# A change to a kernel

A Trainium2 kernel in raw Bass. Each change is traced through the code before it is run; then its result is given, and at the end why.

## The inputs

From the reference program:

~~~python
kernel_name = 'mk_xattn_ffn_d2_seqx_r4_48d137'
~~~

The reference program's inputs, by name, type and shape:

~~~text
x: float32 [32, 112, 256]
ctx_768: float32 [32, 375, 192]
L0_xattn_w_q: float32 [256, 256]
L0_xattn_b_q: float32 [256]
L0_xattn_w_k: float32 [192, 256]
L0_xattn_b_k: float32 [256]
L0_xattn_w_v: float32 [192, 256]
L0_xattn_b_v: float32 [256]
L0_xattn_w_o: float32 [256, 256]
L0_xattn_b_o: float32 [256]
L0_ffn_ln1_w: float32 [256]
L0_ffn_ln1_b: float32 [256]
L0_ffn_ln2_w: float32 [256]
L0_ffn_ln2_b: float32 [256]
L0_ffn_Wqkv: float32 [256, 768]
L0_ffn_bqkv: float32 [768]
L0_ffn_Wo: float32 [256, 256]
L0_ffn_bo: float32 [256]
L0_ffn_gate_W: float32 [256, 8]
L0_ffn_fc1_w: float32 [8, 1024, 256]
L0_ffn_fc1_b: float32 [8, 1024]
L0_ffn_fc2_w: float32 [8, 256, 1024]
L0_ffn_fc2_b: float32 [8, 256]
L1_xattn_Wq: float32 [256, 512]
L1_xattn_Wk: float32 [192, 512]
L1_xattn_Wv: float32 [192, 512]
L1_xattn_Wo: float32 [512, 256]
L1_xattn_bo: float32 [256]
L1_ffn_weight: float32 [256, 256]
L1_ffn_bias: float32 [256]
~~~

## The kernel

This version passes the check below. Parts that the changes do not touch are left out, as marked.

~~~python
from contextlib import ExitStack
import concourse.bass as bass
from concourse import mybir
F32 = mybir.dt.float32
F32R = mybir.dt.float32r
BF16 = mybir.dt.bfloat16
U32 = mybir.dt.uint32
ALU = mybir.AluOpType
ACT = mybir.ActivationFunctionType
AX = mybir.AxisListType.X
NB = 32
T = 112
D = 256
CTX = 375
CTXE = CTX + 1
KC = 125
# ... lines 17 to 20 left out
TILE = 128
# ... lines 22 to 27 left out
LENT = 8
RETURNS = 3
MX_MAX = 7.5
ROOM = 6 * 2 * HID
def wait(eng, sem, value):
    if isinstance(value, int) and value <= 0:
        return
    eng.wait_ge(sem, value)
def exists(b, n=NB):
    return not isinstance(b, int) or 0 <= b < n
def over_batches(eng, step, before=1, after=1, first=2, last=2):
# ... lines 39 to 45 left out
def over_tiles(eng, step, after=1):
# ... lines 47 to 54 left out
class Core:
    def __init__(self, nc, ctx, name, psum, units, keys, chunk, vdim):
        self.keys, self.chunk, self.chunks, self.vdim = keys, chunk, keys // chunk, vdim
        self.out = psum["out"]
        self.scores = [t[0:T, :, 0:keys] for t in psum["scores"]]
        self.score_sums = [t[0:T, :, 0:keys + 1] for t in psum["scores"]]
        self.turned = psum["turned"][0:chunk, :, 0:self.chunks * T]
# ... lines 62 to 71 stand in the diff
            of = terms(u, j)
            for i, (q, k) in enumerate(of):
                last = pe.matmul(self.score_sums[u % 2][:, j, :], q, k, start=i == 0, stop=i == len(of) - 1)
        last.then_inc(self.scores_ready, 1)
    def pe_turn(self, pe, u, ident):
        for j in range(2):
            for c in range(self.chunks):
                last = pe.transpose(self.turned[:, j, c * T:(c + 1) * T], self.probs[u][:, j, c * self.chunk:(c + 1) * self.chunk], ident[0:T, 0:T])
        last.then_inc(self.turned_ready, 1)
    def pe_values(self, pe, u, v):
        for c in range(self.chunks):
            for j in range(2):
                last = pe.matmul(self.out[self.vdim * j:self.vdim * (j + 1), u * T:(u + 1) * T], v(u, j, c), self.probsT[u][:, j, c, :],
                                 start=(c == 0), stop=(c == self.chunks - 1), tile_position=(0, self.vdim * j), skip_group_check=True)
# ... lines 86 to 98 stand in the diff
        for j in range(2):
            last = act.activation(self.probs[u][:, j, :], self.scores[u % 2][:, j, :], ACT.Exp,
                                  bias=self.negmax[:, u, j:j + 1], accum_out=self.sums[:, u, j:j + 1])
        last.then_inc(self.exp_ready, 1)
class Norm:
    def __init__(self, nc, ctx, name, consts):
        sb = lambda n, shape: ctx.enter_context(nc.sbuf_tensor(f"{name}_{n}", shape, F32))
        sem = lambda n: ctx.enter_context(nc.semaphore(f"{name}_{n}"))
# ... lines 107 to 112 left out
    def dve_moments(self, dve, n, rows):
        dve.memset(self.held[:, 0:1], 0.0)
        dve.bn_stats(self.stats[:, :], rows).then_inc(self.moments_ready, 1)
# ... lines 116 to 123 left out
    def dve_apply(self, dve, n, out, rows):
        dve.wait_ge(self.rstd_ready, 2 * n + 2)
        dve.wait_ge(self.moments_ready, 2 * n + 2)
        dve.tensor_scalar(out, rows, self.moments[:, 0:1], self.rstd[:, 1:2], ALU.subtract, ALU.mult)\
# ... lines 128 to 132 left out
        last = pe.matmul(dst, left, right, start=(i == 0), stop=(i == len(terms) - 1))
# ... lines 134 to 136 left out
def cross_first(nc, mem, ctx_t, w, residual):
    H, HD = 16, 16
    HALF = 2 * T
    with ExitStack() as ctx:
        first_sem = ctx.enter_context(nc.semaphore("a_first"))
        sb = lambda n, shape, dt=F32: ctx.enter_context(nc.sbuf_tensor(f"a_{n}", shape, dt))
        sem = lambda n: ctx.enter_context(nc.semaphore(f"a_{n}"))
        ident, psum = mem["ident"], mem["psum"]
        proj, outs, quad, plain = psum["proj"], psum["out"], psum["quad"], psum["turned"]
# ... lines 146 to 155 left out
        cT, cH, cL = ([sb(f"c{n}{i}", [CK, 2, CTXE], dt) for i in range(2)] for n, dt in (("T", F32), ("H", F32R), ("L", F32R)))
# ... lines 157 to 162 left out
        kT = sb("kT", [128, 2, CTXE])
        kH, kL = ([sb(f"k{n}{i}", [128, 2, CTXE], F32R) for i in range(2)] for n in "HL")
# ... lines 165 to 169 left out
        oT, oT2 = sb("oT", [128, 4, T]), sb("oT2", [128, 2, T])
        recip, on, o = sb("recip", [T, H]), sb("on", [T, D]), sb("o", [T, D])
# ... lines 172 to 176 left out
        xT_mm, xT_ready = sem("xT_mm"), sem("xT_ready")
# ... lines 178 to 180 left out
        v_mm, v_ready = sem("v_mm"), sem("v_ready")
        plain_ready, max_ready, shift_mm, shift_ready = sem("plain_ready"), sem("max_ready"), sem("shift_mm"), sem("shift_ready")
        scores_ready, exp_ready, values_ready = sem("scores_ready"), sem("exp_ready"), sem("values_ready")
        oT_ready, rows_mm, recip_ready, on_ready = sem("oT_ready"), sem("rows_mm"), sem("recip_ready"), sem("on_ready")
        oT2_mm, oT2_ready, op_mm, o_biased, x_ready = sem("oT2_mm"), sem("oT2_ready"), sem("op_mm"), sem("o_biased"), sem("x_ready")
        mem["spent"], mem["first_done"] = range(first_sem.num, x_ready.num + 1), o_biased
        mem["first_v"], mem["first_q"], mem["first_shift"], mem["first_max"], mem["first_xT"], mem["first_exp"] = \
            v_ready, q_whole, shift_ready, max_ready, xT_ready, exp_ready
        def emit(block):
            @block.sync
            def _(sp):
# ... lines 192 to 198 left out
                sp.dma_start(mem["ident"][:, :], w["ident"]).then_inc(weights_in, 16)
# ... lines 200 to 219 left out
            def _(pool):
# ... lines 221 to 237 left out
                def k_low(b, to, t):
                    pool.wait_ge(k_high, 2 * b + t + 1)
                    pool.tensor_tensor(kL[to][:, t, :], kT[:, t, :], kH[to][:, t, :], ALU.subtract).then_inc(k_ready, 1)
                def double_norm(b):
# ... lines 242 to 244 left out
                    pool.tensor_tensor(u_spread[:, :], var.to_broadcast([T, 2]), var_scale[:, :], ALU.mult).then_inc(u_step, 1)
# ... lines 246 to 248 left out
                    pool.tensor_tensor(row(rates, b), u_spread[:, :], mem["minus_half"][0:T, :].to_broadcast([T, 2]), ALU.pow).then_inc(u_step, 1)
                    pool.wait_ge(u_step, U_STEP * b + 3)
                    pool.tensor_tensor(row(shifts, b), u_minus[:, :].to_broadcast([T, 2]), row(rates, b), ALU.mult).then_inc(rates_ready, 1)
                def step(b, par):
# ... lines 253 to 255 left out
                    if exists(b - 1):
                        pool.wait_ge(o_biased, b)
                        x = row(residual, b - 1)
                        pool.tensor_tensor(x, x, o[:, :], ALU.add).then_inc(x_ready, 1)
# ... lines 260 to 280 left out
            def _(act):
                act.wait_ge(wk_in, 16)
                act.activation(wkH[:, :, :], wk[:, :, :], ACT.Copy).then_inc(w_high, 1)
                act.wait_ge(wv_in, 16)
                act.activation(wvH[:, :, :], wv[:, :, :], ACT.Copy).then_inc(w_high, 1)
                act.wait_ge(bk_in, 16)
                def k_copy(b, t):
                    act.wait_ge(k_mm, 2 * b + t + 1)
                    wait(act, k_ready, 2 * (b - 1) + t + 1)
                    act.activation(kT[:, t, :], proj[:, 0:CTXE], ACT.Identity, bias=bk[:, t:t + 1]).then_inc(k_whole, 1)
                def exp(b, i):
                    act.wait_ge(scores_ready, 3 * b + i + 1)
                    wait(act, values_ready, 2 * (b - 1) + (1 if i == 0 else 2))
                    act.activation(probsT[:, 2 * i:2 * i + 2, :, :].rearrange("p c r x -> p r c x"),
                                   quad[0:KC, :, 0:2 * HALF].rearrange("p r (c x) -> p r c x", c=2), ACT.Exp).then_inc(exp_ready, 1)
                def shift_copy(b, t):
                    act.wait_ge(shift_mm, 2 * b + t + 1)
                    act.activation(shift[:, t, :], plain[:, 0, 0:HALF], ACT.Copy).then_inc(shift_ready, 1)
# ... lines 299 to 332 left out
            def _(dve):
# ... lines 334 to 347 left out
                def maximum(b, at, t, e, half=None):
                    dve.wait_ge(plain_ready, 6 * b + at)
                    rows = negmax[:, t, e, :].rearrange("p (r c) -> p r c", c=32)
# ... lines 351 to 370 left out
                def step(b, par):
# ... lines 372 to 382 left out
                    if exists(b):
                        rows = outs[0:T, :].rearrange("p (h c) -> p h c", c=32)
# ... lines 385 to 427 left out
            def _(pe):
                pe.wait_ge(w_split, 1)
                def step(b, par):
# ... lines 431 to 435 left out
                    def v_product(c):
                        keys = slice(c * KC, (c + 1) * KC)
                        to = proj[0:KC, D:2 * D] if c == 1 else proj[0:KC, 0:D]
                        return chain(pe, to, [(cH[par][:, 0, keys], wvH[:, 0, :]), (cH[par][:, 0, keys], wvL[:, :]), (cL[par][:, 0, keys], wvH[:, 0, :]),
                                              (cH[par][:, 1, keys], wvH[:, 1, :]), (cL[par][:, 1, keys], wvH[:, 1, :])])
                    def plain_scores(of, t, e, half=None):
                        for r in range(4) if half is None else (2 * half, 2 * half + 1):
                            rows = slice(32 * r, 32 * r + 32)
                            to = quad[0:T, r, 0:CTXE] if half is None else plain[0:T, r % 2, 0:CTXE]
                            last = pe.matmul(to, qH[of][rows, t, e, :], kH[of][rows, t, :], start=True, stop=True)
                        last.then_inc(plain_ready, 1)
                    def scores(of, i):
                        for half in range(2):
                            t, c = divmod(2 * i + half, 3)
                            keys = slice(c * KC, (c + 1) * KC)
                            for term in range(4):
                                for r in range(4):
                                    rows = slice(32 * r, 32 * r + 32)
# ... lines 454 to 574 left out
def self_attention(nc, mem, w, residual):
    H, HD = 16, 16
    with ExitStack() as ctx:
        sb = lambda n, shape, dt=F32: ctx.enter_context(nc.sbuf_tensor(f"s_{n}", shape, dt))
        sem = lambda n: ctx.enter_context(nc.semaphore(f"s_{n}"))
        ident, psum = mem["ident"], mem["psum"]
        quad, pa, pb, pc, outs = psum["quad"], psum["proj"], psum["turned"][:, 0], psum["turned"][:, 1], psum["out"]
# ... lines 582 to 603 left out
        oT, oT2 = sb("oT", [128, 4, T]), sb("oT2", [128, 2, T])
        recip, on, o = sb("recip", [T, H]), sb("on", [T, D]), sb("o", [T, D])
# ... lines 606 to 614 left out
        before, ones = sb("before", [T, T], BF16), sb("ones", [T, T], BF16)
# ... lines 616 to 618 left out
        chosen, earlier = sb("chosen", [T, NE], BF16), sb("earlier", [T, NE], BF16)
# ... lines 620 to 627 left out
        v_mm, v_ready = sem("v_mm"), sem("v_ready")
        plain_mm, max_ready, shift_mm, shift_ready = sem("plain_mm"), sem("max_ready"), sem("shift_mm"), sem("shift_ready")
        scores_mm, exp_ready, values_mm = sem("scores_mm"), sem("exp_ready"), sem("values_mm")
        oT_ready, rows_mm, recip_ready, on_ready = sem("oT_ready"), sem("rows_mm"), sem("recip_ready"), sem("on_ready")
        oT2_mm, oT2_ready, op_mm, o_biased, o_added = sem("oT2_mm"), sem("oT2_ready"), sem("op_mm"), sem("o_biased"), sem("o_added")
        x_ready, n2_kept, n2_ready, nn_ready = sem("x_ready"), sem("n2_kept"), sem("n2_ready"), sem("nn_ready")
# ... lines 634 to 641 left out
            (before[:, :], w["before"]), (expert_no[:, :], w["expert_no"]), (tile_no[:, :], w["tile_no"]),
# ... lines 643 to 761 left out
        def emit(block):
# ... lines 763 to 892 left out
            def _(dve):
# ... lines 894 to 938 left out
                def step(b, par):
# ... lines 940 to 962 left out
                    if exists(b - 1):
                        rows = outs[0:T, :].rearrange("p (h c) -> p h c", c=32)
# ... lines 965 to 1161 left out
MX_LINKS = 12
WARM = 40
def experts(nc, mem, w, residual):
    with ExitStack() as ctx:
        sb = lambda n, shape: ctx.enter_context(nc.sbuf_tensor(f"e_{n}", shape, F32))
        sem = lambda n: ctx.enter_context(nc.semaphore(f"e_{n}"))
        psum, ident = mem["psum"], mem["ident"]
# ... lines 1169 to 1186 left out
        xT_mm, xT_ready = sem("xT_mm"), sem("xT_ready")
# ... lines 1188 to 1196 left out
        def emit(block):
# ... lines 1198 to 1271 left out
            def _(dve):
                dve.wait_ge(mem["routed"], 1)
                done = [0]
# ... lines 1275 to 1319 left out
            def _(pe):
# ... lines 1321 to 1324 left out
                def step(t, par):
# ... lines 1326 to 1336 left out
                    if exists(nxt, MOE_TILES):
                        pe.wait_ge(x_in[1 - par], 8 * (nxt + par + 1))
                        wait(pe, xT_ready, nxt)
# ... lines 1340 to 1342 left out
                    if exists(t - 1, MOE_TILES):
# ... lines 1344 to 1347 left out
                        for c in range(NCH):
                            rows, cols = slice(c * TILE, (c + 1) * TILE), slice(c * D, (c + 1) * D)
# ... lines 1350 to 1358 left out
def cross_last(nc, mem, ctx_t, w, residual, out):
    H, HD = 8, 64
    U = H // 2
    INNER = H * HD
    with ExitStack() as ctx:
        sb = lambda n, shape, dt=F32: ctx.enter_context(nc.sbuf_tensor(f"c_{n}", shape, dt))
        sem = lambda n: ctx.enter_context(nc.semaphore(f"c_{n}"))
        ident, psum = mem["ident"], mem["psum"]
        proj = psum["proj"]
# ... lines 1368 to 1370 left out
        cT, cH, cL = ([sb(f"c{n}{i}", [CK, 2, CTXE], dt) for i in range(2)] for n, dt in (("T", F32), ("H", F32R), ("L", F32R)))
# ... lines 1372 to 1378 left out
        core = Core(nc, ctx, "c", psum, U, CTX, KC, HD)
# ... lines 1380 to 1386 left out
        oT = sb("oT", [128, 4, T])
# ... lines 1388 to 1393 left out
        xT_mm, xT_ready = sem("xT_mm"), sem("xT_ready")
# ... lines 1395 to 1397 left out
        v_mm, v_ready = sem("v_mm"), sem("v_ready")
        o_ready, op_mm, xb_ready, x_ready = sem("o_ready"), sem("op_mm"), sem("xb_ready"), sem("x_ready")
        mx_step, xd_ready, xdT_mm, xdT_ready = sem("mx_step"), sem("xd_ready"), sem("xdT_mm"), sem("xdT_ready")
        f_mm, xf_ready, f_ready, f_out = sem("f_mm"), sem("xf_ready"), sem("f_ready"), [sem("f_out0"), sem("f_out1")]
        w_mm, w_out = sem("w_mm"), sem("w_out")
        wf_ps = psum["out"][:, :].rearrange("p (i o) -> p i o", i=2)
        CUT = (0, 3, 8, MX_LINKS)
# ... lines 1405 to 1419 left out
        def round_weights(act):
            act.wait_ge(wk_in, 16)
            act.activation(wkH[:, :, :], wk[:, :, :], ACT.Copy).then_inc(w_high, 1)
            act.wait_ge(wv_in, 16)
            act.activation(wvH[:, :, :], wv[:, :, :], ACT.Copy).then_inc(w_high, 1)
        mem["preload"], mem["round_weights"] = preload, round_weights
        def emit(block):
            @block.sync
            def _(sp):
                def step(b, par):
# ... lines 1430 to 1433 left out
                    if isinstance(b, int) and 0 <= b < RETURNS:
                        rows = slice(LENT + b * (NB - LENT) // RETURNS, LENT + (b + 1) * (NB - LENT) // RETURNS)
                        sp.dma_start(residual[0:T, rows, :], mem["kept_rows"][:, rows.start - LENT:rows.stop - LENT, :]).then_inc(mem["returned"], 16)
                    if exists(b - 3):
                        sp.wait_ge(f_ready, b - 2)
# ... lines 1439 to 1443 left out
            def _(pool):
# ... lines 1445 to 1472 left out
                for i in range(2):
                    last = pool.memset(cT[i][:, :, CTX:CTXE], 0.0)
# ... lines 1475 to 1492 left out
                def step(b, par):
# ... lines 1494 to 1503 left out
                    if exists(b):
                        pool.wait_ge(mixed, 2 * b + 2)
                        wait(pool, x_ready, b - 1)
                        pool.tensor_tensor(xb[par][:, :], row(residual, b), bo[0:T, :], ALU.add).then_inc(xb_ready, 1)
                    if exists(b - 1):
                        pool.wait_ge(x_ready, b)
                        wait(pool, f_ready, b - 2)
# ... lines 1511 to 1530 left out
            def _(act):
                act.wait_ge(gap, 1)
                act.activation(ratio[:, :], ratio[:, :], ACT.Exp).then_inc(ratioed, 1)
                def step(b, par):
                    if isinstance(b, int) and b == -2:
                        act.wait_ge(w_mm, 1)
                        act.activation(mem["wf_t"][:, :, :], wf_ps, ACT.Copy).then_inc(w_out, 1)
                    if exists(b - 1):
                        act.wait_ge(core.turned_ready, 4 * b - 2)
                        wait(act, core.values_ready, 4 * b - 6)
                        core.act_spread(act, 1)
                    if exists(b):
                        act.wait_ge(k_whole, 4 * b + 2)
                        wait(act, core.scores_ready, 4 * b - 5)
                        act.activation(kH[par][:, 3, :], kT[:, 3, :], ACT.Copy).then_inc(k_high, 1)
# ... lines 1546 to 1551 stand in the diff
                        wait(act, core.turned_ready, 4 * b - 2)
                        core.act_exp(act, 1)
                    if exists(b - 1):
                        act.wait_ge(core.turned_ready, 4 * b - 1)
                        wait(act, core.values_ready, 4 * b - 5)
                        core.act_spread(act, 2)
                    if exists(b + 1):
                        act.wait_ge(q_mm, b + 2)
                        wait(act, q_ready, b + 1)
                        act.activation(qT[:, :, :].rearrange("p k t -> p (k t)"), psum["quad"][:, 1, :][:, 0:4 * T], ACT.Copy, scale=HD ** -0.5).then_inc(q_whole, 1)
                    if exists(b - 1):
                        act.wait_ge(core.turned_ready, 4 * b)
                        wait(act, core.values_ready, 4 * b - 4)
                        core.act_spread(act, 3)
                    if exists(b + 1):
                        act.wait_ge(q_whole, b + 2)
                        wait(act, core.scores_ready, 4 * b)
                        act.activation(qH[1 - par][:, :, :], qT[:, :, :], ACT.Copy).then_inc(q_high, 1)
                    if exists(b):
                        act.wait_ge(core.max_ready, 4 * b + 3)
                        wait(act, core.turned_ready, 4 * b)
                        core.act_exp(act, 3)
                    if exists(b + 1):
                        act.wait_ge(k_mm, 4 * b + 5)
                        wait(act, k_ready, 4 * b + 1)
                        act.activation(kT[:, 0, :], psum["turned"][:, 1, :][:, 0:CTXE], ACT.Copy).then_inc(k_whole, 1)
                    if exists(b + 1):
                        act.wait_ge(k_whole, 4 * b + 5)
                        wait(act, core.scores_ready, 4 * b - 3)
                        act.activation(kH[1 - par][:, 0, :], kT[:, 0, :], ACT.Copy).then_inc(k_high, 1)
                    if exists(b + 1):
                        act.wait_ge(k_mm, 4 * b + 6)
                        wait(act, k_ready, 4 * b + 3)
                        act.activation(kT[:, 3, :], psum["turned"][:, 0, :][:, 0:CTXE], ACT.Copy).then_inc(k_whole, 1)
                    if exists(b):
                        act.wait_ge(core.max_ready, 4 * b + 4)
                        wait(act, core.turned_ready, 4 * b - 1)
                        core.act_exp(act, 2)
                    if exists(b + 1):
                        act.wait_ge(k_mm, 4 * b + 7)
                        wait(act, k_ready, 4 * b + 4)
                        act.activation(kT[:, 2, :], psum["quad"][:, 3, :][:, 0:CTXE], ACT.Copy).then_inc(k_whole, 1)
# ... lines 1594 to 1600 stand in the diff
                        act.activation(v[par][:, 2, :], proj[0:KC, 0:INNER], ACT.Copy).then_inc(v_ready, 1)
                    if exists(b + 1):
                        act.wait_ge(k_mm, 4 * b + 8)
                        wait(act, k_ready, 4 * b + 2)
                        act.activation(kT[:, 1, :], psum["quad"][:, 2, :][:, 0:CTXE], ACT.Copy).then_inc(k_whole, 1)
                    if exists(b):
                        act.wait_ge(core.turned_ready, 4 * b + 1)
                        wait(act, core.values_ready, 4 * b - 3)
                        core.act_spread(act, 0)
                    if exists(b + 1):
                        act.wait_ge(k_whole, 4 * b + 8)
                        wait(act, core.scores_ready, 4 * b - 2)
                        act.activation(kH[1 - par][:, 1, :], kT[:, 1, :], ACT.Copy).then_inc(k_high, 1)
                    if exists(b):
                        act.wait_ge(v_mm, 3 * b + 2)
                        wait(act, core.values_ready, 4 * b - 4)
                        act.activation(v[par][:, 0, :], psum["quad"][:, 0, :][0:KC, 0:INNER], ACT.Copy).then_inc(v_ready, 1)
                    if exists(b):
                        act.wait_ge(v_mm, 3 * b + 3)
                        wait(act, core.values_ready, 4 * b - 4)
                        act.activation(v[par][:, 1, :], psum["quad"][:, 1, :][0:KC, 0:INNER], ACT.Copy).then_inc(v_ready, 1)
                    if exists(b + 1):
                        act.wait_ge(k_whole, 4 * b + 7)
                        wait(act, core.scores_ready, 4 * b)
                        act.activation(kH[1 - par][:, 2, :], kT[:, 2, :], ACT.Copy).then_inc(k_high, 1)
                    if exists(b - 2):
                        act.wait_ge(xdT_mm, b - 1)
                        wait(act, f_mm, b - 2)
                        act.activation(xdT[:, :, :].rearrange("p k t -> p (k t)"), psum["quad"][:, 3, :][:, 0:2 * T], ACT.Copy).then_inc(xdT_ready, 1)
                    if exists(b + 2):
                        act.wait_ge(xT_mm, b + 3)
                        wait(act, q_mm, b + 2)
                        act.activation(xT[:, :, :].rearrange("p k t -> p (k t)"), proj[:, 0:2 * T], ACT.Copy).then_inc(xT_ready, 1)
                over_batches(act, step, 2, 2, 4, 2)
            @block.vector
            def _(dve):
# ... lines 1637 to 1640 left out
                dve.reciprocal(mem["gates"][0][:, :], denom[:, :]).then_inc(gated, 1)
                dve.wait_ge(gated, 2)
                dve.tensor_tensor(mem["gates"][1][:, :], mem["gates"][0][:, :], ratio[:, :], ALU.mult).then_inc(gated, 1)
                dve.wait_ge(gated, 3)
                dve.wait_ge(weights_in, 16 * len(loads))
                def mix(n, par):
# ... lines 1647 to 1649 left out
                    for s in range(TOP):
# ... lines 1651 to 1653 left out
                        dve.scalar_tensor_tensor(x, got[par][s][:, :], mem["gates"][s][:, bass.ds(n, 1)], x,
                                                 ALU.mult, ALU.add).then_inc(mixed, 1)
                def quantise(n, part):
                    done = [MX_LINKS * n + CUT[part]]
                    def link(instruction):
                        done[0] = done[0] + 1
                        instruction.then_inc(mx_step, 1)
                        dve.wait_ge(mx_step, done[0])
# ... lines 1662 to 1667 left out
                def step(b, par):
                    if exists(b + 1):
                        dve.wait_ge(core.scores_ready, 4 * b + 5)
                        core.dve_max(dve, 0)
# ... lines 1672 to 1680 stand in the diff
                        dve.wait_ge(xb_ready, b)
                        dve.tensor_tensor(row(residual, b - 1), proj[0:T, 0:D], xb[1 - par][:, :], ALU.add).then_inc(x_ready, 1)
# ... lines 1683 to 1691 stand in the diff
                        wait(dve, f_out[par], 8 * (b - 2 - (par)))
                        dve.tensor_tensor(fo[par][:, :], proj[0:T, D:2 * D], xf[par][:, :], ALU.add).then_inc(f_ready, 1)
                    if exists(b + 1):
                        dve.wait_ge(core.scores_ready, 4 * b + 7)
                        core.dve_max(dve, 3)
# ... lines 1697 to 1705 stand in the diff
                        norm_f.dve_apply(dve, b - 1, xq[:, :], row(residual, b - 1))
                        dve.wait_ge(norm_f.rows_ready, b)
# ... lines 1708 to 1713 stand in the diff
                        quantise(b - 1, 1)
                    if exists(b - 1):
                        quantise(b - 1, 2)
                    if exists(b + 4):
                        dve.wait_ge(mixed, 2 * b + 10)
# ... lines 1719 to 1725 stand in the diff
                pe.wait_ge(mem["last_y"], MOE_TILES)
                pe.wait_ge(mem["wf_ready"], 1)
                for i in range(2):
                    for o in range(2):
                        last = pe.transpose(wf_ps[:, i, o * 128:(o + 1) * 128], mem["wf"][:, o * D + i * 128:o * D + (i + 1) * 128], ident[:, :])
                last.then_inc(w_mm, 1)
                pe.wait_ge(k_split, 2)
                def k_product(to, of, tile):
                    cols = slice(tile * 128, (tile + 1) * 128)
                    chain(pe, to[:, 0:CTXE], [(wkH[:, 0, cols], cH[of][:, 0, :]), (wkH[:, 0, cols], cL[of][:, 0, :]), (wkL[:, cols], cH[of][:, 0, :]),
                                              (wkH[:, 1, cols], cH[of][:, 1, :]), (wkH[:, 1, cols], cL[of][:, 1, :])]).then_inc(k_mm, 1)
                def v_product(to, of, chunk):
                    keys = slice(chunk * KC, (chunk + 1) * KC)
                    chain(pe, to[0:KC, 0:INNER], [(cH[of][:, 0, keys], wvH[:, 0, :]), (cH[of][:, 0, keys], wvL[:, :]), (cL[of][:, 0, keys], wvH[:, 0, :]),
                                                  (cH[of][:, 1, keys], wvH[:, 1, :]), (cL[of][:, 1, keys], wvH[:, 1, :])]).then_inc(v_mm, 1)
                def q_product(to):
                    for t in range(4):
                        for k in range(2):
                            last = pe.matmul(to[:, t * T:(t + 1) * T], wq[:, k, t * 128:(t + 1) * 128], xT[:, k, :], start=(k == 0), stop=(k == 1))
                    last.then_inc(q_mm, 1)
                def scores(of, u):
                    def terms(u, j):
                        rows = slice(64 * j, 64 * j + 64)
                        return split_terms((qH[of][rows, u, :], qL[of][rows, u, :]), (kH[of][rows, u, :], kL[of][rows, u, :]))
# ... lines 1750 to 1752 left out
                def turn_rows(to, rows, done):
                    for k in range(2):
                        last = pe.transpose(to[:, k * T:(k + 1) * T], rows[:, k * 128:(k + 1) * 128], ident[0:T, 0:T])
                    last.then_inc(done, 1)
                def out_product(to):
                    for k in range(4):
                        last = pe.matmul(to[0:T, 0:D], oT[:, k, :], wo[:, k, :], start=(k == 0), stop=(k == 3))
                    last.then_inc(op_mm, 1)
                def last_product(to):
                    for k in range(2):
                        last = pe.matmul(to[0:T, D:2 * D], xdT[:, k, :], mem["wf_t"][:, k, :], start=(k == 0), stop=(k == 1))
                    last.then_inc(f_mm, 1)
                def step(b, par):
                    if exists(b - 3):
# ... lines 1767 to 1769 left out
                        elif exists(b - 1):
                            wait(pe, core.exp_ready, 4 * b - 1)
                        elif exists(b - 4):
                            wait(pe, xdT_ready, b - 3)
                        turn_rows(psum["quad"][:, 3, :], xd, xdT_mm)
                    if exists(b + 1):
                        pe.wait_ge(norm.rows_ready, b + 2)
                        if exists(b - 1):
                            wait(pe, v_ready, 3 * b - 2)
                        elif exists(b - 3) or exists(b - 4):
                            if exists(b - 3):
                                wait(pe, x_ready, b - 2)
                            if exists(b - 4):
                                wait(pe, f_ready, b - 3)
                        elif exists(b):
                            wait(pe, xT_ready, b + 1)
                        turn_rows(proj, xn, xT_mm)
                    if exists(b):
                        pe.wait_ge(q_ready, b + 1)
                        pe.wait_ge(k_ready, 4 * b + 1)
                        if exists(b - 1):
                            wait(pe, v_ready, 3 * b - 1)
                        if exists(b - 1):
                            wait(pe, v_ready, 3 * b)
# ... lines 1794 to 1796 left out
                    if exists(b):
# ... lines 1798 to 1801 left out
                        elif exists(b - 1):
                            wait(pe, core.exp_ready, 4 * b - 1)
# ... lines 1804 to 1808 left out
                    if exists(b - 2):
                        pe.wait_ge(o_ready, b - 1)
                        if exists(b + 1):
                            wait(pe, xT_ready, b + 2)
                        elif exists(b - 1):
                            wait(pe, v_ready, 3 * b - 2)
                        elif exists(b - 3) or exists(b - 4):
                            if exists(b - 3):
                                wait(pe, x_ready, b - 2)
                            if exists(b - 4):
                                wait(pe, f_ready, b - 3)
                        out_product(proj)
                    if exists(b - 3):
                        pe.wait_ge(xdT_ready, b - 2)
                        if exists(b + 1):
                            wait(pe, xT_ready, b + 2)
                        elif exists(b - 1):
                            wait(pe, v_ready, 3 * b - 2)
                        elif exists(b - 3) or exists(b - 4):
                            if exists(b - 3):
                                wait(pe, x_ready, b - 2)
                            if exists(b - 4):
# ... lines 1831 to 1837 stand in the diff
                            wait(pe, k_whole, 4 * b + 2)
                        elif exists(b - 2):
                            wait(pe, core.spread_act, 4 * b - 4)
                        if exists(b - 1):
# ... lines 1842 to 1846 left out
                        core.pe_turn(pe, 2, ident)
                    if exists(b + 1):
                        pe.wait_ge(xT_ready, b + 2)
                        if isinstance(b, int) and b + 1 == 0:
                            pe.wait_ge(weights_in, 16 * len(loads))
                        if exists(b):
                            wait(pe, core.exp_ready, 4 * b + 1)
                        elif exists(b - 1):
# ... lines 1855 to 1861 stand in the diff
                            wait(pe, k_whole, 4 * b + 2)
                        elif exists(b - 2):
                            wait(pe, core.spread_act, 4 * b - 4)
# ... lines 1865 to 1870 left out
                        core.pe_turn(pe, 3, ident)
                    if exists(b):
                        pe.wait_ge(q_ready, b + 1)
                        pe.wait_ge(k_ready, 4 * b + 3)
                        if exists(b):
                            wait(pe, core.exp_ready, 4 * b + 2)
                        elif exists(b - 1):
                            wait(pe, core.exp_ready, 4 * b - 1)
                        if exists(b):
                            wait(pe, core.exp_ready, 4 * b + 2)
# ... lines 1881 to 1883 left out
                    if exists(b):
                        pe.wait_ge(q_ready, b + 1)
                        pe.wait_ge(k_ready, 4 * b + 4)
                        if exists(b):
                            wait(pe, core.exp_ready, 4 * b + 1)
                        elif exists(b - 1):
                            wait(pe, v_ready, 3 * b - 1)
                        if exists(b + 1):
                            wait(pe, q_whole, b + 2)
                        elif exists(b):
                            wait(pe, core.exp_ready, 4 * b + 1)
                        elif exists(b - 1):
                            wait(pe, v_ready, 3 * b)
                        scores(par, 2)
# ... lines 1898 to 1904 stand in the diff
                    if exists(b - 1):
                        pe.wait_ge(core.spread_act, 4 * b - 2)
                        pe.wait_ge(v_ready, 3 * b)
                        core.pe_values(pe, 1, v_of(1 - par))
                    if exists(b - 1):
                        pe.wait_ge(core.spread_act, 4 * b - 1)
                        pe.wait_ge(v_ready, 3 * b)
                        core.pe_values(pe, 2, v_of(1 - par))
                    if exists(b - 1):
                        pe.wait_ge(core.spread_act, 4 * b)
                        pe.wait_ge(v_ready, 3 * b)
                        core.pe_values(pe, 3, v_of(1 - par))
                    if exists(b + 1):
                        pe.wait_ge(c_split, 2 * b + 4)
                        if exists(b - 1):
                            wait(pe, core.spread_act, 4 * b)
                        elif exists(b):
                            wait(pe, k_whole, 4 * b + 1)
                        k_product(psum["turned"][:, 1, :], 1 - par, 0)
                    if exists(b + 1):
# ... lines 1925 to 1929 left out
                        k_product(psum["turned"][:, 0, :], 1 - par, 3)
                    if exists(b):
# ... lines 1932 to 1934 left out
                        if exists(b - 2) or exists(b - 3):
                            if exists(b - 2):
                                wait(pe, x_ready, b - 1)
                            if exists(b - 3):
                                wait(pe, f_ready, b - 2)
                        elif exists(b - 2) or exists(b - 3):
                            if exists(b - 2):
                                wait(pe, x_ready, b - 1)
                            if exists(b - 3):
                                wait(pe, f_ready, b - 2)
                        elif exists(b + 1):
                            wait(pe, xT_ready, b + 2)
                        v_product(proj, par, 2)
                    if exists(b + 1):
                        pe.wait_ge(c_split, 2 * b + 4)
                        if exists(b):
                            wait(pe, core.exp_ready, 4 * b + 3)
                        elif exists(b - 3):
                            wait(pe, xdT_ready, b - 2)
                        k_product(psum["quad"][:, 3, :], 1 - par, 2)
                    if exists(b + 1):
                        pe.wait_ge(c_split, 2 * b + 4)
                        if exists(b):
# ... lines 1958 to 1964 stand in the diff
                            wait(pe, core.spread_act, 4 * b)
                        if exists(b + 1):
                            wait(pe, k_whole, 4 * b + 5)
                        elif exists(b - 1):
                            wait(pe, core.spread_act, 4 * b)
                        core.pe_turn(pe, 0, ident)
                    if exists(b):
                        pe.wait_ge(c_split, 2 * b + 2)
                        if exists(b):
                            wait(pe, core.exp_ready, 4 * b + 4)
                        elif exists(b - 1):
                            wait(pe, v_ready, 3 * b - 1)
                        v_product(psum["quad"][:, 0, :], par, 0)
                    if exists(b):
                        pe.wait_ge(c_split, 2 * b + 2)
                        if exists(b):
                            wait(pe, core.exp_ready, 4 * b + 4)
                        elif exists(b + 1):
                            wait(pe, q_whole, b + 2)
                        elif exists(b - 1):
# ... lines 1985 to 1991 stand in the diff
                            wait(pe, k_whole, 4 * b + 6)
                        elif exists(b - 1):
                            wait(pe, core.spread_act, 4 * b)
# ... lines 1995 to 2000 left out
                        core.pe_turn(pe, 1, ident)
                over_batches(pe, step, 1, 3, 6, 2)
    return emit
def program(nc, names, args, out):
    w = dict(zip(names, args))
    ctx_t = w["ctx_t"]
    with ExitStack() as ctx:
        sb = lambda n, shape, dt=F32: ctx.enter_context(nc.sbuf_tensor(n, shape, dt))
        sem = lambda n: ctx.enter_context(nc.semaphore(n))
        pb = lambda n, shape: ctx.enter_context(nc.psum_tensor(n, shape, F32))
        quad = pb("ps_quad", [128, 4, 512])
        mem = {
            "psum": {"quad": quad, "scores": [quad[:, 0:2, :], quad[:, 2:4, :]],
                     "turned": pb("ps_turned", [128, 2, 512]), "out": pb("ps_out", [128, 512]), "proj": pb("ps_proj", [128, 512])},
            "ident": sb("ident", [128, 128]), "minus_half": sb("minus_half", [128, 1]), "eps": sb("eps", [128, 1]), "qmask": sb("qmask", [128, 2]),
# ... lines 2016 to 2036 left out
        last = cross_last(nc, mem, ctx_t, w, residual, out)
# ... lines 2038 to 2040 left out
def kernel(**inputs):
# ... lines 2042 to 2060 left out
    a["ident"] = np.eye(128, dtype=np.float32)
# ... lines 2062 to 2079 left out
~~~

## The check

Each version is built for the chip and then run in the instruction-level simulator with its race detector on. The run must end, and the outputs must be finite and agree with the reference within bounds. A version can fail by a data race, a semaphore race, a deadlock, NaN or inf, wrong values, a read of memory that it has not written, or a refusal by the build. The simulator fills memory that was never written with NaN and refuses most reads of bytes that still belong to an earlier tile. The race detector takes semaphore waits and drains, with what follows from them, as order. Queue order serves between TensorE's matmuls and transposes, except in the row-tile case below; on another engine it does not order a compute instruction's write after an earlier compute instruction's read, whatever the distance. It also counts as data races, when nothing orders them, two engines on one PSUM bank and 32-partition quadrant, reads included; two matmuls from different row tiles of one tiling mode into one bank and quadrant; and two Pool instructions in which different Q7 cores both read or both write the same 16 partitions, the cores being counted from each operand's start partition. A wait on an engine's compute instruction covers its earlier compute instructions. Most reads of SBUF or PSUM bytes last written under another tensor's name are refused, padding included.

## Change 1, to the kernel above

~~~diff
--- before.py
+++ after.py
@@ -62,10 +62,13 @@
         sb = lambda n, shape: ctx.enter_context(nc.sbuf_tensor(f"{name}_{n}", shape, F32))
         sem = lambda n: ctx.enter_context(nc.semaphore(f"{name}_{n}"))
         self.negmax, self.sums, self.recip = (sb(n, [T, units, 2]) for n in ("negmax", "sums", "recip"))
+        self.share, self.units = sb("share", [T, units, 2, vdim]), units
+        self.shares = [psum["turned"][:, 0:2, CTXE:CTXE + T], psum["quad"][:, 2:4, CTXE:CTXE + T]]
         self.probs = [sb(f"probs{i}", [T, 2, keys]) for i in range(units)]
         self.probsT = [sb(f"probsT{i}", [chunk, 2, self.chunks, T]) for i in range(units)]
         self.scores_ready, self.max_ready, self.exp_ready = sem("scores_ready"), sem("max_ready"), sem("exp_ready")
-        self.recip_ready, self.probs_ready, self.turned_ready = sem("recip_ready"), sem("probs_ready"), sem("turned_ready")
+        self.recip_ready, self.share_ready, self.turned_ready = sem("recip_ready"), sem("share_ready"), sem("turned_ready")
+        self.share_mm, self.o_copied = sem("share_mm"), sem("o_copied")
         self.spread_act, self.values_ready = sem("spread_act"), sem("values_ready")
     def pe_scores(self, pe, u, terms):
         for j in range(2):
@@ -86,13 +89,20 @@
         last.then_inc(self.values_ready, 1)
     def dve_max(self, dve, u):
         dve.tensor_reduce(self.negmax[:, u, :], self.scores[u % 2], AX, ALU.max, negate=True).then_inc(self.max_ready, 1)
-    def dve_normalise(self, dve, u, done):
-        dve.reciprocal(self.recip[:, u, :], self.sums[:, u, :]).then_inc(self.recip_ready, 1)
+    def pe_share(self, pe, ident):
+        for u in range(self.units):
+            last = pe.transpose(self.shares[u // 2][:, u % 2, :], self.share[:, u, :, :].rearrange("p j d -> p (j d)"), ident[0:T, 0:T])
+        last.then_inc(self.share_mm, 1)
+    def dve_share(self, dve, done):
+        dve.reciprocal(self.recip[:, :, :], self.sums[:, :, :]).then_inc(self.recip_ready, 1)
         dve.wait_ge(self.recip_ready, done)
-        for j in range(2):
-            p = self.probs[u][:, j, :]
-            last = dve.tensor_scalar(p, p, self.recip[:, u, j:j + 1], None, ALU.mult)
-        last.then_inc(self.probs_ready, 1)
+        dve.tensor_copy(self.share[:, :, :, :], self.recip[:, :, :].unsqueeze(3).to_broadcast([T, self.units, 2, self.vdim]))\
+           .then_inc(self.share_ready, 1)
+    def dve_normalise(self, dve, oT):
+        for i in range(2):
+            rows = oT[:, 2 * i:2 * i + 2, :]
+            last = dve.tensor_tensor(rows, rows, self.shares[i], ALU.mult)
+        return last
     def act_spread(self, act, u):
         act.activation(self.probsT[u][:, :, :, :].rearrange("p h c t -> p h (c t)"), self.turned, ACT.Copy).then_inc(self.spread_act, 1)
     def act_exp(self, act, u):
@@ -1546,6 +1556,7 @@
                     if exists(b):
                         act.wait_ge(core.max_ready, 4 * b + 1)
                         wait(act, core.turned_ready, 4 * b - 3)
+                        wait(act, core.recip_ready, b)
                         core.act_exp(act, 0)
                     if exists(b):
                         act.wait_ge(core.max_ready, 4 * b + 2)
@@ -1594,7 +1605,7 @@
                     if exists(b - 1):
                         act.wait_ge(core.values_ready, 4 * b)
                         wait(act, op_mm, b - 1)
-                        act.activation(oT[:, :, :].rearrange("p k t -> p (k t)"), psum["out"][:, 0:4 * T], ACT.Copy).then_inc(o_ready, 1)
+                        act.activation(oT[:, :, :].rearrange("p k t -> p (k t)"), psum["out"][:, 0:4 * T], ACT.Copy).then_inc(core.o_copied, 1)
                     if exists(b):
                         act.wait_ge(v_mm, 3 * b + 1)
                         wait(act, core.values_ready, 4 * b - 4)
@@ -1672,9 +1683,6 @@
                     if exists(b + 1):
                         dve.wait_ge(core.scores_ready, 4 * b + 6)
                         core.dve_max(dve, 1)
-                    if exists(b):
-                        dve.wait_ge(core.exp_ready, 4 * b + 3)
-                        core.dve_normalise(dve, 3, 4 * b + 4)
                     if exists(b - 1):
                         dve.wait_ge(op_mm, b)
                         wait(dve, f_mm, b - 1)
@@ -1683,9 +1691,6 @@
                     if exists(b - 1):
                         dve.wait_ge(x_ready, b)
                         norm_f.dve_moments(dve, b - 1, row(residual, b - 1))
-                    if exists(b + 1):
-                        dve.wait_ge(core.exp_ready, 4 * b + 6)
-                        core.dve_normalise(dve, 1, 4 * b + 5)
                     if exists(b - 2):
                         dve.wait_ge(f_mm, b - 1)
                         dve.wait_ge(xf_ready, b - 1)
@@ -1697,9 +1702,6 @@
                     if exists(b + 1):
                         dve.wait_ge(core.scores_ready, 4 * b + 8)
                         core.dve_max(dve, 2)
-                    if exists(b + 1):
-                        dve.wait_ge(core.exp_ready, 4 * b + 5)
-                        core.dve_normalise(dve, 0, 4 * b + 6)
                     if exists(b + 4):
                         mix(b + 4, par)
                     if exists(b - 1):
@@ -1708,6 +1710,10 @@
                     if exists(b + 3):
                         wait(dve, xT_mm, b + 3)
                         norm.dve_apply(dve, b + 3, xn[:, :], row(residual, b + 3))
+                    if exists(b):
+                        dve.wait_ge(core.o_copied, b + 1)
+                        dve.wait_ge(core.share_mm, b + 1)
+                        core.dve_normalise(dve, oT).then_inc(o_ready, 1)
                     if exists(b - 1):
                         quantise(b - 1, 0)
                     if exists(b - 1):
@@ -1719,7 +1725,8 @@
                         norm.dve_moments(dve, b + 4, row(residual, b + 4))
                     if exists(b + 1):
                         dve.wait_ge(core.exp_ready, 4 * b + 8)
-                        core.dve_normalise(dve, 2, 4 * b + 7)
+                        wait(dve, core.share_mm, b + 1)
+                        core.dve_share(dve, b + 2)
                 over_batches(dve, step, 4, 2, 4, 4)
             @block.tensor
             def _(pe):
@@ -1831,7 +1838,7 @@
                                 wait(pe, f_ready, b - 3)
                         last_product(proj)
                     if exists(b - 1):
-                        pe.wait_ge(core.probs_ready, 4 * b - 1)
+                        pe.wait_ge(core.exp_ready, 4 * b)
                         if exists(b - 1):
                             wait(pe, core.spread_act, 4 * b - 2)
                         elif exists(b):
@@ -1855,7 +1862,10 @@
                             wait(pe, v_ready, 3 * b)
                         q_product(psum["quad"][:, 1, :])
                     if exists(b - 1):
-                        pe.wait_ge(core.probs_ready, 4 * b)
+                        pe.wait_ge(core.share_ready, b)
+                        wait(pe, o_ready, b - 1)
+                        core.pe_share(pe, ident)
+                        pe.wait_ge(core.exp_ready, 4 * b - 1)
                         if exists(b - 1):
                             wait(pe, core.spread_act, 4 * b - 1)
                         elif exists(b):
@@ -1898,7 +1908,7 @@
                     if exists(b - 1):
                         pe.wait_ge(core.spread_act, 4 * b - 3)
                         pe.wait_ge(v_ready, 3 * b)
-                        wait(pe, o_ready, b - 1)
+                        wait(pe, core.o_copied, b - 1)
                         if isinstance(b, int) and b == 1:
                             pe.wait_ge(w_out, 1)
                         core.pe_values(pe, 0, v_of(1 - par))
@@ -1958,7 +1968,7 @@
                             wait(pe, core.exp_ready, 4 * b + 3)
                         k_product(psum["quad"][:, 2, :], 1 - par, 1)
                     if exists(b):
-                        pe.wait_ge(core.probs_ready, 4 * b + 2)
+                        pe.wait_ge(core.exp_ready, 4 * b + 1)
                         if exists(b + 1):
                             wait(pe, k_whole, 4 * b + 6)
                         elif exists(b - 1):
@@ -1985,7 +1995,7 @@
                             wait(pe, v_ready, 3 * b)
                         v_product(psum["quad"][:, 1, :], par, 1)
                     if exists(b):
-                        pe.wait_ge(core.probs_ready, 4 * b + 1)
+                        pe.wait_ge(core.exp_ready, 4 * b + 2)
                         if exists(b):
                             wait(pe, core.spread_act, 4 * b + 1)
                         elif exists(b + 1):
~~~

### Trace

1. Hunks in order.
- `Core.__init__`: adds SBUF `share` [112, 4, 2, 64] and PSUM views `shares`: `turned[:, 0:2, 376:488]` and `quad[:, 2:4, 376:488]`. Replaces `probs_ready` by `share_ready`, and adds `share_mm` and `o_copied`.
- Methods: adds `pe_share` (4 transposes) and `dve_share` (reciprocal and broadcast copy); `dve_normalise` now multiplies `oT` by `shares`.
- ACT: exp 0 also waits `recip_ready >= b`; the `oT` copy increments `o_copied`.
- DVE: four old normalises go; one normalise after `norm.dve_apply` raises `o_ready`; `dve_share` ends the step.
- PE: `pe_turn` waits move to `exp_ready`; `pe_share` comes before turn 3; values 0 waits `o_copied`.

2. Shapes and arithmetic. `pe_values` writes head (u, j) to partitions 64j..64j+63, columns u*112 on. Transposing `share[:, u]` as "p (j d)" puts 1/sum(u, j, t) on partition 64j+d, column t. So `shares[i]` [128, 2, 112] matches `oT[:, 2i:2i+2, :]`. Columns 376 to 487 fit a 512-word bank. The multiply has one SBUF and one PSUM input and writes SBUF; the Trainium skill's PSUM page allows one PSUM tensor input to VectorE. `share` grows SBUF by 2048 bytes per partition; the total cannot be formed from the printed lines. Scaling after the value product is the same algebra.

3. Exp counts. ACT issues exp 0, 1, 3, 2, so `exp_ready` reads 4b+1, 4b+2, 4b+3, 4b+4. Turn 0 waits 4b+1, turn 1 4b+2, turn 2 (batch b-1) 4b, turn 3 (batch b-1) 4b-1. Each names its own exp; these close.

4. Does the handshake deadlock? `dve_share` for batch n runs at the end of DVE step n-1, after `exp_ready >= 4n+4` (ACT step n) and `share_mm >= n` (PE step n, batch n-1). It gives `share_ready` = n+1, which `pe_share` of batch n awaits in PE step n+1. Before it in DVE step n-1 stands the normalise of batch n-1, needing `o_copied >= n` from ACT step n, where that copy follows exp 2 of batch n. PE step n gives it values after all four score products. Exp 0 of batch n+1 waits `recip_ready >= n+1`, raised at DVE step n-1. No cycle appears in the printed waits.

5. Reuse of `recip`, `share`, `sums`. `recip` is rewritten after `share_mm`, which follows the PE's wait on `share_ready`, which follows the copy that read `recip`. `share` itself is guarded by the same wait. `sums` is rewritten by exp 0 after `recip_ready >= b`; the later exps follow it on ACT. These close. For n = 0 the skipped waits guard nothing earlier.

6. PE `pe_share` against ACT on the `turned` banks. Take PE step b = 1. The order is: `pe_turn(pe, 2, ident)` for batch 0, which raises `turned_ready` to 3; `q_product`; then `pe.wait_ge(core.share_ready, b)`, `wait(pe, o_ready, b - 1)` (value 0, skipped), `core.pe_share(pe, ident)`; and only afterwards `wait(pe, core.spread_act, 4 * b - 1)`, value 3.
ACT meanwhile does `act.wait_ge(core.turned_ready, 4 * b - 1)` = 3 and `core.act_spread(act, 2)`, reading `turned[0:125, 0:2, 0:336]`. `pe_share` writes `turned[:, 0:2, 376:488]`: the same two banks, all quadrants, different columns.

7. Could some earlier wait order spread 2 before `pe_share`? `share_ready >= 1` rests on `exp_ready >= 4`, in ACT step 0. `q_product` waits `xT_ready >= 3` (ACT step 0 end) and `exp_ready >= 5`, which is exp 0 of batch 1. In ACT step 1 the order is spread 1, kH 3, exp 0, exp 1, then spread 2. So exp 0 precedes spread 2 and says nothing about it. The only wait covering spread 2, `spread_act >= 3`, is after the writes. No wait of ACT's spread 2 follows `pe_share` either, as `turned_ready` 3 is raised by turn 2. The pair is unordered. The PSUM page says a different address in the same bank and quadrant still collides, so disjoint columns do not save it. For a middle trip b = 10, `o_ready >= 9` is batch 8's normalise at DVE step 8; it rests on ACT step 9's copy, again before spread 2 of ACT step 10. The same holds to the last batch.

8. `pe_share` against quad banks 2 and 3. At b = 1, scores 1 of batch 1 (`score_sums[1]` = `quad[:, 2:4]`) are produced before the turns. ACT exp 1 and DVE max 1 read those banks. The `exp_ready >= 4b+2` wait, which would cover both reads, stands later, before scores 3; `pe_share` has seen only 4b+1. DVE max 1 may also be in progress. The exact scores lines are partly left out, but `k_ready` counts and DVE's order 0, 1, 3, 2 agree with it. A second unordered bank pair.

9. DVE's read of `shares`. DVE waits `o_copied` and `share_mm`. PE in the same step issues `k_product(psum["turned"][:, 1, :], ...)` after the values, waiting `c_split` and `spread_act 4b`, neither of which follows DVE's normalise. `o_ready` is awaited only next step. So DVE's read of `turned` can overlap PE's write to that bank: another conflict. The data would survive, because k products write columns 0 to 375 and `first_mm` clears bits, not data.

10. `oT` itself. ACT copies after `op_mm`; DVE multiplies in place after `o_copied`; PE `out_product` waits `o_ready` b-1 for batch b-2, which the second `tensor_tensor` raises and so covers the first. Values 0 waiting `o_copied` b-1 suffices, as only ACT reads `out`. This closes.

11. Weighing. Values, counts and handshakes are consistent, and no legality fault shows in the new operands. The first fault met is step 6: `pe_share` writes the `turned` banks with no wait on spread 2, which reads those banks and is awaited one call too late. Steps 8 and 9 add further bank conflicts. The forecast is a data race by PSUM bank, from around batch 0's `pe_share`.

Verdict before the run: it fails with a data race (chance of passing: 4 in 100).

### Result

The version failed with a data race.

~~~text
PsumBankConflict: PSUM bank conflict (core 0): PE WRITE(ps_turned) and the earlier Activation READ(ps_turned) both use PSUM bank 4, partitions 0-31, and nothing orders them: the earlier instruction is Activation instruction #1605 and engine PE is only synchronized with Activation instructions through #1602.
Prior Instruction I-7797 : ACT Activation wait:S[c_turned_ready]>=3 out=[dt.float32@c_probsT2_set:[[672, 125], [1, 672]]] in=[dt.float32@ps_turned_set:[[1024, 125], [512, 2], [1, 336]], 0, 1, 0] func=ActivationFunctionType.Copy  update:S[c_spread_act]++1
Current Instruction I-9545 :  PE Matmult wait:S[c_share_ready]>=1 out=[dt.float32@ps_turned_set+376:[[1024, 128], [1, 112]]] in=[dt.float32@ident_set:[[128, 112], [1, 112]], dt.float32@c_share_set:[[512, 112], [1, 128]]] start_tensor_calc=True stop_tensor_calc=True is_transpose=True tile_size=(128, 128) tile_position=(0, 0) 
~~~

## Trying a fix

Step 6 found it: I-9545 is `pe_share` writing `ps_turned+376`, bank 4; I-7797 is ACT's spread 2, #1605, while PE has seen only #1602. Steps 8 and 9 hold too. Bank `out` suits `shares`: it idles between the `oT` copy and the next values, so `o_copied` and `o_ready` can fence it.

~~~diff
--- before.py
+++ after.py
@@ -64,5 +64,5 @@
         self.negmax, self.sums, self.recip = (sb(n, [T, units, 2]) for n in ("negmax", "sums", "recip"))
         self.share, self.units = sb("share", [T, units, 2, vdim]), units
-        self.shares = [psum["turned"][:, 0:2, CTXE:CTXE + T], psum["quad"][:, 2:4, CTXE:CTXE + T]]
+        self.shares = [self.out[:, 2 * i * T:2 * (i + 1) * T].rearrange("p (u t) -> p u t", u=2) for i in range(2)]
         self.probs = [sb(f"probs{i}", [T, 2, keys]) for i in range(units)]
         self.probsT = [sb(f"probsT{i}", [chunk, 2, self.chunks, T]) for i in range(units)]
@@ -1863,7 +1863,4 @@
                         q_product(psum["quad"][:, 1, :])
                     if exists(b - 1):
-                        pe.wait_ge(core.share_ready, b)
-                        wait(pe, o_ready, b - 1)
-                        core.pe_share(pe, ident)
                         pe.wait_ge(core.exp_ready, 4 * b - 1)
                         if exists(b - 1):
@@ -1909,5 +1906,5 @@
                         pe.wait_ge(core.spread_act, 4 * b - 3)
                         pe.wait_ge(v_ready, 3 * b)
-                        wait(pe, core.o_copied, b - 1)
+                        wait(pe, o_ready, b - 1)
                         if isinstance(b, int) and b == 1:
                             pe.wait_ge(w_out, 1)
@@ -2010,4 +2007,8 @@
                             wait(pe, core.spread_act, 4 * b)
                         core.pe_turn(pe, 1, ident)
+                    if exists(b - 1):
+                        pe.wait_ge(core.share_ready, b)
+                        pe.wait_ge(core.o_copied, b)
+                        core.pe_share(pe, ident)
                 over_batches(pe, step, 1, 3, 6, 2)
     return emit
~~~

Bank `out` now passes from PE values to the ACT copy, to `pe_share`, to the DVE multiply and back to PE, with a wait at every handover; 448 columns fit. The later `pe_share` needs only ACT's copy of that step and the previous DVE step's `share_ready`, so no cycle shows. The risk is a left-out wait, or an order that the removed `probs_ready` waits used to supply and the first fault hid. Chance of passing: 83 in 100.

The patched version passed the check.

The run confirms that moving `shares` into bank `out`, with `o_copied` before `pe_share` and `o_ready` before the next values, cures the fault; the patched version was not run on a chip. The hunks were not tested apart. It gives up transposing shares before the value products: they now wait for that step's `oT` copy. "Steps 8 and 9 hold too" is too wide: step 9's `k_product` has finished before DVE reads. Nor is the `share_ready` that `pe_share` awaits in PE step b from DVE step b-1: DVE step b-2 raises it.

## Why change 1 failed

The rule is in the message and on the Trainium skill's PSUM page: bank and quadrant count, not the address, so columns clear of the spread's 336 do not help. Before the change PE wrote the `turned` banks in `cross_last` only in turns and k products, and the printed waits put these behind ACT's reads there; the waits of `k_product(psum["turned"][:, 0, :], 1 - par, 3)` are left out.

A chip would be harmed when the two overlap: the PSUM page reports `PSUM_COLLISION` and mostly wrong data for the colliding reader.

The trace in hindsight. Steps 6 and 7 decided it: the right pair, the late `spread_act` wait, and exp 0 as the last ACT work PE had seen, which the message's numbers bear out.

Step 9 is false where it says DVE's read "can overlap PE's write to that bank" by `k_product(psum["turned"][:, 1, :], ...)`. ACT's `o_copied` copy comes after its `kT` copies, which wait `k_mm` 4b+5 to 4b+7, so that product has finished before DVE reads. "The data would survive" is false too for an overlap on a chip: it looks only at columns, and a colliding read mostly returns wrong data. The later `pe_turn(pe, 0, ident)`, whose printed waits name only ACT, is an open pair, and `shares[1]` leaves `k_product(psum["quad"][:, 2, :], 1 - par, 1)` open too, as `o_copied` does not wait for `k_mm` 4b+8; neither was run.

Step 8 rests partly on left-out lines for where scores 1 stand; its pair was not run. The patched version has neither doubt: no share transposes go to `quad` or `turned`.

To carry over. When a change puts new data in unused columns of a PSUM bank, check that every other engine still reading or writing that bank and quadrant is waited for before the new write, not just before the next old one, and that later accesses there by other engines wait for the new write and the new read.
